# Feed-forward phase: where the vector engine waits for the clearing of the accumulator

A Trainium2 kernel in raw Bass, reviewed for correctness before it was run.

## The reference

~~~python
import numpy as np
import jax
import jax.numpy as jnp
def _softmax(x, axis=-1):
    return jax.nn.softmax(x, axis=axis)
def _gelu(x):
    return jax.nn.gelu(x, approximate=True)
def _silu(x):
    return jax.nn.silu(x)
def _sigmoid(x):
    return jax.nn.sigmoid(x)
def _layernorm(x, axis=-1, eps=1e-05):
    m = jnp.mean(x, axis=axis, keepdims=True)
    v = jnp.var(x, axis=axis, keepdims=True)
    return (x - m) / jnp.sqrt(v + eps)
def _scatter_add(tgt, idx, src, axis=0):
    return tgt.at[idx].add(src)
def _segment_sum(src, seg, n):
    return jax.ops.segment_sum(src, seg, n)
kernel_name = 'mk_sandwich_d2_jaxref_r4_243eb2'
def setup_inputs(seed: int=0):
    np.random.seed(seed)
    _w = jnp.asarray
    def _L0_attn_setup():
        import jax, jax.numpy as jnp
        import numpy as np
        import math
        H = 512
        NH = 16
        HD = H // NH
        THETA = 10000.0
        def rotate_half(x):
            x1, x2 = (x[..., :HD // 2], x[..., HD // 2:])
            return jnp.concatenate((-x2, x1), axis=-1)
        def rope_tables(seq_len, dtype):
            inv_freq = 1.0 / THETA ** (np.arange(0, HD, 2, dtype=np.float32) / HD)
            t = np.arange(seq_len, dtype=np.float32)
            freqs = np.einsum('i,j->ij', t, inv_freq)
            emb = np.concatenate((freqs, freqs), axis=-1)
            return (jnp.asarray(np.cos(emb), dtype), jnp.asarray(np.sin(emb), dtype))
        key = jax.random.key(seed)
        ks = jax.random.split(key, 5)
        B, S = (2, 512)
        scale = 1.0 / math.sqrt(H)
        return {'hidden_states': jax.random.normal(ks[0], (B, S, H), jnp.float32), 'Wq': jax.random.normal(ks[1], (H, H), jnp.float32) * scale, 'Wk': jax.random.normal(ks[2], (H, H), jnp.float32) * scale, 'Wv': jax.random.normal(ks[3], (H, H), jnp.float32) * scale, 'Wo': jax.random.normal(ks[4], (H, H), jnp.float32) * scale}
    _L0_attn_in = _L0_attn_setup()
    def _L0_ffn_setup():
        import jax, jax.numpy as jnp
        import numpy as np
        DIM_IN = 512
        DIM_HIDDEN = 2048
        key = jax.random.key(seed)
        k_x, k_g, k_u, k_d = jax.random.split(key, 4)
        s_in = 1.0 / np.sqrt(DIM_IN)
        s_hid = 1.0 / np.sqrt(DIM_HIDDEN)
        x = jax.random.normal(k_x, (4, 512, DIM_IN), dtype=jnp.float32)
        w_gate = jax.random.uniform(k_g, (DIM_HIDDEN, DIM_IN), jnp.float32, -s_in, s_in)
        w_up = jax.random.uniform(k_u, (DIM_HIDDEN, DIM_IN), jnp.float32, -s_in, s_in)
        w_down = jax.random.uniform(k_d, (DIM_IN, DIM_HIDDEN), jnp.float32, -s_hid, s_hid)
        return {'x': x, 'w_gate': w_gate, 'w_up': w_up, 'w_down': w_down}
    _L0_ffn_in = _L0_ffn_setup()
    def _L1_attn_setup():
        import jax, jax.numpy as jnp
        import numpy as np
        EPS = 1e-06
        H, NOPE, ROPE, VD = (16, 128, 64, 128)
        QHD = NOPE + ROPE
        SCALE = QHD ** (-0.5)
        THETA = 10000.0
        def rmsnorm(x, w):
            x32 = x.astype(jnp.float32)
            var = jnp.mean(x32 * x32, axis=-1, keepdims=True)
            return (w * (x32 * jax.lax.rsqrt(var + EPS))).astype(x.dtype)
        def rope_cos_sin(seq_len):
            inv_freq = 1.0 / THETA ** (jnp.arange(0, ROPE, 2, dtype=jnp.float32) / ROPE)
            t = jnp.arange(seq_len, dtype=jnp.float32)
            freqs = jnp.outer(t, inv_freq)
            emb = jnp.concatenate([freqs, freqs], -1)
            return (jnp.cos(emb), jnp.sin(emb))
        def rotate_half(x):
            x1, x2 = (x[..., :x.shape[-1] // 2], x[..., x.shape[-1] // 2:])
            return jnp.concatenate([-x2, x1], axis=-1)
        key = jax.random.key(seed)
        ks = jax.random.split(key, 6)
        B, S, D = (2, 512, 512)
        return {'hidden_states': jax.random.normal(ks[0], (B, S, D), jnp.float32), 'q_a_w': jax.random.normal(ks[1], (384, D), jnp.float32) * 0.02, 'q_a_ln_w': jnp.ones((384,), jnp.float32), 'q_b_w': jax.random.normal(ks[2], (H * QHD, 384), jnp.float32) * 0.02, 'kv_a_w': jax.random.normal(ks[3], (128 + ROPE, D), jnp.float32) * 0.02, 'kv_a_ln_w': jnp.ones((128,), jnp.float32), 'kv_b_w': jax.random.normal(ks[4], (H * (NOPE + VD), 128), jnp.float32) * 0.02, 'o_w': jax.random.normal(ks[5], (D, H * VD), jnp.float32) * 0.02}
    _L1_attn_in = _L1_attn_setup()
    def _L1_ffn_setup():
        import jax, jax.numpy as jnp
        import numpy as np
        GROUP_SIZE = 64
        def ternary_quant(w_fp32, g=GROUP_SIZE):
            w = w_fp32.astype(jnp.bfloat16)
            w_g = w.reshape(-1, g)
            scale = jnp.clip(jnp.mean(jnp.abs(w_g), axis=-1, keepdims=True), 1e-08, None)
            q = jnp.clip(jnp.round(w_g / scale), -1, 1)
            w_hat = (q * scale).reshape(w.shape)
            return w + jax.lax.stop_gradient(w_hat - w)
        def rms_norm(x):
            eps = jnp.finfo(x.dtype).eps.astype(jnp.float32)
            xf = x.astype(jnp.float32)
            inv = jax.lax.rsqrt(jnp.mean(xf * xf, axis=-1, keepdims=True) + eps)
            return (xf * inv).astype(x.dtype)
        key = jax.random.key(seed)
        k1, k2, k3 = jax.random.split(key, 3)
        B, S, D = (2, 512, 512)
        H = 4 * D
        x = jax.random.normal(k1, (B, S, D), dtype=jnp.float32).astype(jnp.bfloat16)
        w_gate_up = jax.random.normal(k2, (2 * H, D), dtype=jnp.float32) * 0.02
        w_proj = jax.random.normal(k3, (D, H), dtype=jnp.float32) * 0.02
        return {'x': x, 'w_gate_up': w_gate_up, 'w_proj': w_proj}
    _L1_ffn_in = _L1_ffn_setup()
    _d = {'L0_attn_hidden_states': _L0_attn_in['hidden_states'], 'L0_attn_Wq': _L0_attn_in['Wq'], 'L0_attn_Wk': _L0_attn_in['Wk'], 'L0_attn_Wv': _L0_attn_in['Wv'], 'L0_attn_Wo': _L0_attn_in['Wo'], 'L0_ffn_w_gate': _L0_ffn_in['w_gate'], 'L0_ffn_w_up': _L0_ffn_in['w_up'], 'L0_ffn_w_down': _L0_ffn_in['w_down'], 'L1_attn_q_a_w': _L1_attn_in['q_a_w'], 'L1_attn_q_a_ln_w': _L1_attn_in['q_a_ln_w'], 'L1_attn_q_b_w': _L1_attn_in['q_b_w'], 'L1_attn_kv_a_w': _L1_attn_in['kv_a_w'], 'L1_attn_kv_a_ln_w': _L1_attn_in['kv_a_ln_w'], 'L1_attn_kv_b_w': _L1_attn_in['kv_b_w'], 'L1_attn_o_w': _L1_attn_in['o_w'], 'L1_ffn_w_gate_up': _L1_ffn_in['w_gate_up'], 'L1_ffn_w_proj': _L1_ffn_in['w_proj']}
    _x0 = _d['L0_attn_hidden_states']
    _d['L0_attn_hidden_states'] = jax.random.normal(jax.random.fold_in(jax.random.key(seed), 1), (2, 1024, 512), dtype=_x0.dtype)
    del _x0
    return _d
def reference(L0_attn_hidden_states, L0_attn_Wq, L0_attn_Wk, L0_attn_Wv, L0_attn_Wo, L0_ffn_w_gate, L0_ffn_w_up, L0_ffn_w_down, L1_attn_q_a_w, L1_attn_q_a_ln_w, L1_attn_q_b_w, L1_attn_kv_a_w, L1_attn_kv_a_ln_w, L1_attn_kv_b_w, L1_attn_o_w, L1_ffn_w_gate_up, L1_ffn_w_proj):
    def _L0_attn_ref(hidden_states, Wq, Wk, Wv, Wo):
        import jax, jax.numpy as jnp
        import numpy as np
        import math
        H = 512
        NH = 16
        HD = H // NH
        THETA = 10000.0
        def rotate_half(x):
            x1, x2 = (x[..., :HD // 2], x[..., HD // 2:])
            return jnp.concatenate((-x2, x1), axis=-1)
        def rope_tables(seq_len, dtype):
            inv_freq = 1.0 / THETA ** (np.arange(0, HD, 2, dtype=np.float32) / HD)
            t = np.arange(seq_len, dtype=np.float32)
            freqs = np.einsum('i,j->ij', t, inv_freq)
            emb = np.concatenate((freqs, freqs), axis=-1)
            return (jnp.asarray(np.cos(emb), dtype), jnp.asarray(np.sin(emb), dtype))
        B, S, _ = hidden_states.shape
        def proj(W):
            y = jnp.einsum('bsh,oh->bso', hidden_states, W)
            return y.reshape(B, S, NH, HD).transpose(0, 2, 1, 3)
        q, k, v = (proj(Wq), proj(Wk), proj(Wv))
        cos, sin = rope_tables(S, hidden_states.dtype)
        cos, sin = (cos[None, None], sin[None, None])
        q = q * cos + rotate_half(q) * sin
        k = k * cos + rotate_half(k) * sin
        scores = jnp.einsum('bhqd,bhkd->bhqk', q, k) / math.sqrt(HD)
        causal = jnp.triu(jnp.ones((S, S), bool), k=1)
        scores = jnp.where(causal, -jnp.inf, scores)
        attn = jax.nn.softmax(scores, axis=-1)
        out = jnp.einsum('bhqk,bhkd->bhqd', attn, v)
        out = out.transpose(0, 2, 1, 3).reshape(B, S, H)
        return jnp.einsum('bsh,oh->bso', out, Wo)
    def _L0_ffn_ref(x, w_gate, w_up, w_down):
        import jax, jax.numpy as jnp
        import numpy as np
        DIM_IN = 512
        DIM_HIDDEN = 2048
        gate = jnp.einsum('bsd,hd->bsh', x, w_gate)
        up = jnp.einsum('bsd,hd->bsh', x, w_up)
        gated = jax.nn.silu(gate) * up
        return jnp.einsum('bsh,dh->bsd', gated, w_down)
    def _L1_attn_ref(hidden_states, q_a_w, q_a_ln_w, q_b_w, kv_a_w, kv_a_ln_w, kv_b_w, o_w):
        import jax, jax.numpy as jnp
        import numpy as np
        EPS = 1e-06
        H, NOPE, ROPE, VD = (16, 128, 64, 128)
        QHD = NOPE + ROPE
        SCALE = QHD ** (-0.5)
        THETA = 10000.0
        def rmsnorm(x, w):
            x32 = x.astype(jnp.float32)
            var = jnp.mean(x32 * x32, axis=-1, keepdims=True)
            return (w * (x32 * jax.lax.rsqrt(var + EPS))).astype(x.dtype)
        def rope_cos_sin(seq_len):
            inv_freq = 1.0 / THETA ** (jnp.arange(0, ROPE, 2, dtype=jnp.float32) / ROPE)
            t = jnp.arange(seq_len, dtype=jnp.float32)
            freqs = jnp.outer(t, inv_freq)
            emb = jnp.concatenate([freqs, freqs], -1)
            return (jnp.cos(emb), jnp.sin(emb))
        def rotate_half(x):
            x1, x2 = (x[..., :x.shape[-1] // 2], x[..., x.shape[-1] // 2:])
            return jnp.concatenate([-x2, x1], axis=-1)
        B, S, D = hidden_states.shape
        q_a = hidden_states @ q_a_w.T
        q = rmsnorm(q_a, q_a_ln_w) @ q_b_w.T
        q = q.reshape(B, S, H, QHD).transpose(0, 2, 1, 3)
        q_nope, q_pe = (q[..., :NOPE], q[..., NOPE:])
        ckv_full = hidden_states @ kv_a_w.T
        ckv, k_pe_raw = (ckv_full[..., :128], ckv_full[..., 128:])
        kv = rmsnorm(ckv, kv_a_ln_w) @ kv_b_w.T
        kv = kv.reshape(B, S, H, NOPE + VD).transpose(0, 2, 1, 3)
        k_nope, v = (kv[..., :NOPE], kv[..., NOPE:])
        k_pe = k_pe_raw.reshape(B, 1, S, ROPE)
        cos, sin = rope_cos_sin(S)
        cos, sin = (cos[None, None], sin[None, None])
        q_pe = q_pe * cos + rotate_half(q_pe) * sin
        k_pe = k_pe * cos + rotate_half(k_pe) * sin
        query = jnp.concatenate([q_nope, q_pe], -1)
        key_s = jnp.concatenate([k_nope, jnp.broadcast_to(k_pe, (B, H, S, ROPE))], -1)
        scores = jnp.einsum('bhqd,bhkd->bhqk', query, key_s) * SCALE
        causal = jnp.tril(jnp.ones((S, S), bool))
        scores = jnp.where(causal[None, None], scores, -jnp.inf)
        probs = jax.nn.softmax(scores.astype(jnp.float32), axis=-1).astype(query.dtype)
        attn = jnp.einsum('bhqk,bhkd->bhqd', probs, v)
        attn = attn.transpose(0, 2, 1, 3).reshape(B, S, H * VD)
        return attn @ o_w.T
    def _L1_ffn_ref(x, w_gate_up, w_proj):
        import jax, jax.numpy as jnp
        import numpy as np
        GROUP_SIZE = 64
        def ternary_quant(w_fp32, g=GROUP_SIZE):
            w = w_fp32.astype(jnp.bfloat16)
            w_g = w.reshape(-1, g)
            scale = jnp.clip(jnp.mean(jnp.abs(w_g), axis=-1, keepdims=True), 1e-08, None)
            q = jnp.clip(jnp.round(w_g / scale), -1, 1)
            w_hat = (q * scale).reshape(w.shape)
            return w + jax.lax.stop_gradient(w_hat - w)
        def rms_norm(x):
            eps = jnp.finfo(x.dtype).eps.astype(jnp.float32)
            xf = x.astype(jnp.float32)
            inv = jax.lax.rsqrt(jnp.mean(xf * xf, axis=-1, keepdims=True) + eps)
            return (xf * inv).astype(x.dtype)
        wq_gu = ternary_quant(w_gate_up)
        gu = jnp.einsum('bsd,hd->bsh', x, wq_gu)
        gate, up = jnp.split(gu, 2, axis=-1)
        h = jax.nn.silu(gate) * up
        hn = rms_norm(h)
        wq_p = ternary_quant(w_proj)
        return jnp.einsum('bsh,dh->bsd', hn, wq_p)
    x = L0_attn_hidden_states
    x = x + _layernorm(_L0_attn_ref(_layernorm(x, axis=-1), L0_attn_Wq, L0_attn_Wk, L0_attn_Wv, L0_attn_Wo), axis=-1)
    x = x + _layernorm(_L0_ffn_ref(_layernorm(x, axis=-1), L0_ffn_w_gate, L0_ffn_w_up, L0_ffn_w_down), axis=-1)
    x = x + _layernorm(_L1_attn_ref(_layernorm(x, axis=-1), L1_attn_q_a_w, L1_attn_q_a_ln_w, L1_attn_q_b_w, L1_attn_kv_a_w, L1_attn_kv_a_ln_w, L1_attn_kv_b_w, L1_attn_o_w), axis=-1)
    x = x + _layernorm(_L1_ffn_ref(_layernorm(x, axis=-1), L1_ffn_w_gate_up, L1_ffn_w_proj), axis=-1)
    return x
_drawn_inputs = setup_inputs
def setup_inputs(seed=0):
    import zlib
    import numpy as np
    out = dict(_drawn_inputs(seed))
    spreads = {'L1_attn_q_a_ln_w': (1.0, 0.2), 'L1_attn_kv_a_ln_w': (1.0, 0.2)}
    factors = {}
    for name, (base, spread) in spreads.items():
        noise = np.random.default_rng([zlib.crc32(name.encode()), seed]).standard_normal(out[name].shape)
        drawn = base * np.exp(spread * noise) if base else spread * noise
        out[name] = jnp.asarray(drawn.astype(out[name].dtype))
    for name, factor in factors.items():
        out[name] = (out[name] * factor).astype(out[name].dtype)
    return out
~~~

## The kernel before

This version passed the check below.

Parts that the change does not touch are left out, as marked.

~~~python
from contextlib import ExitStack
import numpy as np
import concourse.bass as bass
from concourse import mybir
F32 = mybir.dt.float32
F32R = mybir.dt.float32r
BF16 = mybir.dt.bfloat16
ACT = mybir.ActivationFunctionType
ALU = mybir.AluOpType
AX = mybir.AxisListType
P = 128
D = 512
KT = D // P
B, S = 2, 1024
TB = S // P
NT = B * TB
SPAN = 512
QT = SPAN // P
EPS_LN = 1e-5
MASKED = -1e30
NH = 16
GROUP_HEADS = 4
HD0 = D // NH
HALF0 = HD0 // 2
HID = 4 * D
HG = 256
NG = HID // HG
NOPE, ROPE, VD, LAT, QL = 128, 64, 128, 128, 384
QHD = NOPE + ROPE
HALF1 = ROPE // 2
EPS_RMS = 1e-6
SCALE0, SCALE1 = float(HD0) ** -0.5, float(QHD) ** -0.5
EPS_F32 = float(np.finfo(np.float32).eps)
GROUP = 64
THREE = [(0, 0), (0, 1), (1, 0)]
# ... lines 36 to 39 left out
class Mem:
    def __init__(self, nc, ctx, tag, sems):
        self.nc, self.ctx, self.tag, self.sems = nc, ctx, tag, sems
    def sb(self, name, shape, dt=F32, side="left"):
        return self.ctx.enter_context(self.nc.sbuf_tensor(f"{self.tag}_{name}", shape, dt, side=side))
    def ps(self, name, shape, dt=F32):
        return self.ctx.enter_context(self.nc.psum_tensor(f"{self.tag}_{name}", shape, dt))
    def sem(self, name):
        handle = self.nc.alloc_semaphore(name=f"{self.tag}_{name}")
# ... lines 49 to 52 left out
def constants(nc, m, ident, ident_bf, mask_bf):
    mask = m.sb("mask", [P, P])
    zeroed, made = m.sem("zeroed"), m.sem("made")
    with nc.Block() as block:
        @block.gpsimd
        def _(pool):
            nc.gpsimd.memset(ident[:, :], 0.0).then_inc(zeroed, 1)
            nc.gpsimd.memset(mask[:, :], 0.0).then_inc(zeroed, 1)
            pool.wait_ge(zeroed, 2)
            nc.gpsimd.affine_select(out=ident[:, :], in_=ident[:, :], compare_op=ALU.not_equal, fill=1.0,
                                    base=0, pattern=[[-1, P]], channel_multiplier=1).then_inc(made, 1)
# ... lines 64 to 69 left out
def transpose_weights(nc, m, ident, jobs, loads, stores=()):
    RING = 4
# ... lines 72 to 117 left out
def norm_transposed(nc, m, ident, src, tiles, xT_hl, loads=()):
    x = m.sb("x", [P, tiles, D])
    RING, LAG = 4, 2
# ... lines 121 to 197 left out
def residual(nc, m, tiles, src, dst, y_of):
    RING, LAG = 4, 2
# ... lines 200 to 258 left out
def project_residual_norm(nc, m, ident, tiles, src, dst, oT, WoT_hl, xT_hl, loads):
    RING = 4
# ... lines 261 to 416 left out
def front_layer0(nc, m, ident, src, weights, rope, qk_dram, v_dram, v32_dram):
    XR = 4
# ... lines 419 to 628 left out
HEADS = B * NH
GROUPS = HEADS // GROUP_HEADS
STACKS = 4
LAG = 3
RING0 = LAG + 3
QW = 3 * HD0
KW = QW + 2
UNITS = [(0, (0, 1)), (0, (2, 3)), (1, (0, 1)), (1, (2, 3)), (1, (4, 5)), (1, (6, 7))]
U = len(UNITS)
FIRST, LAST = -2 * U, HEADS * U + LAG + 1
MAX_PARTS = [(t, c) for t in range(TB) for c in range(0, (t + 1) * P, SPAN)]
# ... lines 640 to 938 left out
SCORES_AT = [[[0], [1, 2], [3], []], [[0, 1], [], [2], [], [3], [], [], []]]
OUTPUTS_AT = [[[], [], [0, 1], [2, 3]], [[0], [1], [2], [3], [], [], [], []]]
# ... lines 941 to 977 left out
WORK = 3
# ... lines 979 to 991 left out
def each_turn(eng, turns, units, run):
# ... lines 993 to 999 left out
    run(numbered(first, {k: 0 for k in start}), 0)
    with eng.Fori(0, turns - 1) as it:
        run(numbered(body, {k: start[k] + it * per[k] for k in start}), it)
    done = turns - 1
    run(numbered(last_events(units), {k: start[k] + done * per[k] for k in start}), done)
def attention_layer1(nc, m, ident, ident_bf, mask, src, out):
    HB = 2
    units = 2 * HB
    turns = NH // HB
    RPT = 3
    S_AHEAD = 2
# ... lines 1011 to 1035 left out
    staged = m.sem("staged")
    zeroed = m.sem("zeroed")
    ones_set = m.sem("ones_set")
    passed = m.sem("passed")
# ... lines 1040 to 1044 left out
    def ring(n, s):
        return (n + QT * s) % RPT
    head_of = lambda it, h: it * HB + h
    block = m.ctx.enter_context(nc.Block())
    @block.sync
# ... lines 1050 to 1065 left out
    def _(pe):
        pe.sem_inc(values_done, RPT)
        def run(events, it):
            for kind, h, s, n, seen in events:
                hp = h % 2
# ... lines 1071 to 1073 left out
                if kind == "X":
                    if n < 2:
                        if n == 0:
                            pe.wait_ge(wabs_loaded[hp], 16 * (it * (HB // 2) + h // 2 + 1))
                        steps = [(j, a, b) for j in range(3) for a, b in THREE]
                        for i, (j, a, b) in enumerate(steps):
# ... lines 1080 to 1082 left out
                    else:
                        if n == 2:
                            pe.wait_ge(staged, head_of(it, h) + 1)
                        for i in range(QT):
                            last = pe.transpose(work[:, slot, i * P:(i + 1) * P],
# ... lines 1088 to 1126 left out
                elif kind == "Y":
                    pe.wait_ge(o_read, seen["O"] + 1)
                    if s == 0 and n == 0:
                        pe.wait_ge(wov_loaded[hp], 16 * (it * (HB // 2) + h // 2 + 1))
                    for i, (a, b) in enumerate(THREE):
                        last = pe.matmul(work[:, slot, :], oT_hl[:, s, a, n * P:(n + 1) * P], wov[:, hp, b, :],
# ... lines 1133 to 1136 left out
    def _(act):
        act.sem_inc(exp_done, S_AHEAD)
        def run(events, it):
            for kind, h, s, n, seen in events:
                hp, slot = h % 2, seen.get("slot")
# ... lines 1142 to 1166 left out
    def _(dve):
        for i in range(WORK):
            dve.sem_inc(work_free[i], 1)
        dve.sem_inc(o_read, 1)
        nc.vector.memset(out[:, :, :], 0.0).then_inc(zeroed, 1)
        dve.wait_ge(zeroed, 1)
        def run(events, it):
            for kind, h, s, n, seen in events:
                hp, slot = h % 2, seen.get("slot")
# ... lines 1176 to 1191 left out
                elif kind == "X" and n < 2:
                    cols = slice(n * SPAN, (n + 1) * SPAN)
                    dve.wait_ge(x_high, 2 * head_of(it, h) + n + 1)
                    nc.vector.tensor_tensor(qa_hl[:, hp, 1, cols], work[:, slot, :], f32(qa_hl[:, hp, 0, cols]),
                                            ALU.subtract).then_inc(work_free[slot], 1)
# ... lines 1197 to 1214 left out
    def _(pool):
        nc.gpsimd.memset(ones[:, :], 1.0).then_inc(ones_set, 1)
        pool.wait_ge(ones_set, 1)
        def pool_wait(sem, value):
            wait(pool, sem, value)
            pool.sem_inc(passed, 1)
        def run(events, it):
            for kind, h, s, n, seen in events:
                if kind == "G":
                    for i in range(WORK):
                        pool_wait(work_full[i], seen[i])
                    x = src["qpe"][:, :, bass.ds(head_of(it, h) * ROPE, ROPE)]
                    nc.gpsimd.tensor_tensor(q_stage[:, :, 0:ROPE], x, ones[:, :, None].to_broadcast([P, TB, ROPE]),
                                            ALU.mult).then_inc(copied, 1)
# ... lines 1229 to 1232 left out
HT = HG // P
SPANS = NT // QT
WBANKS = 3 * HT
TURN_CHUNKS = 12
NGR = D // GROUP
WB, RATIO = 4, 2
# ... lines 1239 to 1273 left out
def each_group(eng, run, quantise, finish=False):
# ... lines 1275 to 1284 left out
    per = count(body)
    with eng.Fori(1, NG // 2 - 1) as it:
        run(numbered(body, {k: at[k] + (it - 1) * per[k] for k in kinds}), it)
    done = NG // 2 - 1
    run(numbered(tail, {k: at[k] + (done - 1) * per[k] for k in kinds}), done)
# ... lines 1290 to 1294 left out
def feed_forward(nc, m, ident, xT_hl, acc, gate, up, down, raw, ternary=None, chunks=None, rows=None):
    PARTS = 1 if ternary is not None else 2
    pairs = [(0, 0), (1, 0)] if ternary is not None else [(0, 0), (1, 0), (0, 1)]
    WC = KT * HG
# ... lines 1299 to 1320 left out
            "cast_done", "total_done", "scale_done", "inverse_made", "ratio_done", "lower_done",
            "level_done", "l_step", "quant_done"))
        chunk_loaded, quant_stored = ([m.sem(f"{n}{i}") for i in range(2)] for n in ("chunk_loaded", "quant_stored"))
    if rows is not None:
        x, z = m.sb("x", [P, 2, QT, D]), m.sb("z", [P, QT, D])
        ones, eps2 = m.sb("ones", [P, 1]), m.sb("eps2", [P, 1])
        stats, mv = m.sb("stats", [P, 2, QT, 6]), m.sb("mv", [P, 2, QT, 2])
        var, root, rstd, shift = (m.sb(n, [P, 2, QT]) for n in ("var", "root", "rstd", "shift"))
        (ones_set, summed, stats_done, mv_done, var_done, root_done, rstd_done, shift_done, z_done, sum_done, sum_last) = (
            m.sem(n) for n in ("ones_set", "summed", "stats_done", "mv_done", "var_done", "root_done", "rstd_done",
                               "shift_done", "z_done", "sum_done", "sum_last"))
        x_loaded = [m.sem(f"x_loaded{i}") for i in range(2)]
        row_stored = [m.sem(f"row_stored{t}") for t in range(QT)]
        row_sums = lambda u: wbank[:, u % 2, 0:2 * QT].bitcast(F32)
    loaded = [m.sem(f"loaded{i}") for i in range(2)]
    zeroed = m.sem("zeroed")
    w_full = m.sem("w_full")
    w_high = m.sem("w_high")
    w_read = m.sem("w_read")
    g_full, u_full = m.sem("g_full"), m.sem("u_full")
    silu_done = m.sem("silu_done")
    hid_done = m.sem("hid_done")
    h_high = m.sem("h_high")
    h_low = m.sem("h_low")
    y_full = m.sem("y_full")
    y_read = m.sem("y_read")
    squared, sq_added = m.sem("squared"), m.sem("sq_added")
    def blocks(half, i):
        w, sub = divmod(i, HT)
        if w < 2:
            tile = raw[:, half, w, :].rearrange("p (h d) -> p h d", h=HT)
            return [tile[:, sub, c * P:(c + 1) * P] for c in range(KT)]
        tile = raw[:, half, 2, :].rearrange("p (o c) -> p o c", o=KT)
        return [tile[:, o, sub * P:(sub + 1) * P] for o in range(KT)]
    def turned_to(half, part, i):
        w, sub = divmod(i, HT)
        if w < 2:
            return wT[:, half, part, w, :].rearrange("p (c h) -> p c h", c=KT)[:, :, sub * P:(sub + 1) * P]
        return wT[:, half, part, 2, sub * D:(sub + 1) * D].rearrange("p (c h) -> p c h", c=KT)
    def bank_view(i):
        return wbank[:, i % 2, 0:SPAN].rearrange("p (c h) -> p c h", c=KT)
    in_groups = lambda x: x.rearrange("p (n g) -> p n g", g=GROUP)
    per_group = lambda x: x[:, :, None].to_broadcast([P, NGR, GROUP])
    block = m.ctx.enter_context(nc.Block())
    @block.sync
    def _(sp):
        def load(g, half):
            sp.wait_ge(w_full, WBANKS * (g - 1))
            for dst, src in group_loads(raw, g, half, gate, up, down):
                sp.dma_start(dst, src).then_inc(loaded[half], 16)
        def load_chunk(c):
            wait(sp, cast_done, c - 1)
            sp.dma_start(chunk[:, c % 2, :], chunks[c][0]).then_inc(chunk_loaded[c % 2], 16)
        def store_chunk(c):
            sp.wait_ge(quant_done, c + 1 + WB)
            sp.dma_start(chunks[c][1], quant[:, c % 2, :]).then_inc(quant_stored[c % 2], 16)
        for half in range(2):
            sp.sem_inc(loaded[half], 48)
        if chunks is None:
            with sp.Fori(1, NG // 2) as i:
                for half in range(2):
                    load(2 * i + half, half)
            if rows is not None:
                src, dst = rows
                def load_rows(u):
                    wait(sp, sum_done, QT * (u - 1))
                    sp.dma_start(x[:, u % 2], src[u * SPAN:(u + 1) * SPAN, :].rearrange("(t p) d -> p t d", p=P)
                                 ).then_inc(x_loaded[u % 2], 16)
                load_rows(0)
                load_rows(1)
                for u in range(SPANS):
                    for t in range(QT):
                        if u < SPANS - 1:
                            sp.wait_ge(sum_done, u * QT + t + 1)
                        else:
                            sp.wait_ge(sum_last, t + 1)
                        n = u * QT + t
                        sp.dma_start(dst[n * P:(n + 1) * P, :], z[:, t, :]).then_inc(row_stored[t], 16)
                    if u + 2 < SPANS:
                        load_rows(u + 2)
                for t in range(QT):
                    sp.wait_ge(row_stored[t], 16 * SPANS)
        else:
            for g in range(2, NG + 2):
                first = (g - 2) * TURN_CHUNKS // 2
                for c in range(first, first + TURN_CHUNKS // 2):
                    load_chunk(c)
                    if c >= 5:
                        store_chunk(c - 5)
                    if g < NG and c == first + 2:
                        load(g, g % 2)
            for c in range(len(chunks) - 5, len(chunks)):
                store_chunk(c)
            for i in range(2):
                sp.wait_ge(quant_stored[i], 16 * (len(chunks) // 2 + 1))
    def load_count(it, half):
        return 48 if it is None else 48 * (it + 1 + half)
    @block.tensor
    def _(pe):
        pe.sem_inc(y_full, 1)
        def run(events, it):
            for kind, half, a, b, seen in events:
                if kind == "W":
                    to = 1 - half
                    if a == 0:
                        pe.wait_ge(loaded[to], load_count(it, half))
                    pe.wait_ge(w_read, seen["W"] + 1)
                    for c, blk in enumerate(blocks(to, a)):
                        last = pe.transpose(wbank[:, a % 2, c * P:(c + 1) * P], blk, turn_ident[:, :])
                    last.then_inc(w_full, 1)
                elif kind == "H":
                    if a == 0 and b == 0:
                        pe.wait_ge(w_read, seen["W"] + 2)
                    pe.wait_ge(hid_done, seen["H"] + 1)
                    for bank, w, full in ((gbank, 0, g_full), (ubank, 1, u_full)):
                        steps = [(c, xa, wa) for c in range(KT) for xa, wa in pairs]
                        for n, (c, xa, wa) in enumerate(steps):
                            last = pe.matmul(bank[:, b, :], wT[:, half, wa, w, c * HG + b * P:c * HG + (b + 1) * P],
                                             xT_hl[:, xa, c, a * SPAN:(a + 1) * SPAN], start=(n == 0),
                                             stop=(n == len(steps) - 1))
                        last.then_inc(full, 1)
                elif kind == "D":
                    if b == 0:
                        pe.wait_ge(h_low, seen["K"] + HT)
                    pe.wait_ge(y_read, seen["D"] + 1)
                    steps = [(ht, ha, wa) for ht in range(HT) for ha, wa in pairs]
                    for n, (ht, ha, wa) in enumerate(steps):
                        last = pe.matmul(ybank[:, b % 2, :], h_hl[:, a % 2, ht, ha, b * P:(b + 1) * P],
                                         wT[:, half, wa, 2, ht * D:(ht + 1) * D],
                                         start=(n == 0), stop=(n == len(steps) - 1))
                    last.then_inc(y_full, 1)
                elif kind == "R":
                    pe.wait_ge(sq_added, seen["K"] + 1)
                    pe.wait_ge(w_read, NG * WBANKS + 2)
                    pe.wait_ge(ones_set, 2)
                    wait(pe, var_done, half - 1)
                    for t in range(QT):
                        tok = (half * QT + t) * P
                        last = pe.matmul(row_sums(half)[:, t:t + 1], squares[:, tok:tok + P], ones[:, :],
                                         start=True, stop=True)
                    last.then_inc(summed, 1)
        each_group(pe, run, chunks is not None, rows is not None)
    @block.scalar
    def _(act):
        if ternary is not None:
            act.sem_inc(w_read, 2)
        def run(events, it):
            for kind, half, a, b, seen in events:
                if kind == "W":
                    act.wait_ge(w_full, seen["W"] + 1)
                    nc.scalar.copy(turned_to(1 - half, 0, a), bank_view(a)
                                   ).then_inc(w_high if ternary is None else w_read, 1)
                elif kind == "H":
                    act.wait_ge(g_full, seen["H"] + 1)
                    nc.scalar.activation(silu[:, b, :], gbank[:, b, :], ACT.Silu).then_inc(silu_done, 1)
                elif kind == "K":
                    act.wait_ge(hid_done, seen["K"] + 1 + HT)
                    if ternary is not None:
                        act.wait_ge(sq_added, seen["K"] + 1)
                        nc.scalar.activation(sq[:, :], hid[:, b, :], ACT.Square).then_inc(squared, 1)
                    wait(act, y_full, seen["D"] + 1 - (b + 1) * QT // HT)
                    nc.scalar.copy(h_hl[:, a % 2, b, 0, :], hid[:, b, :]).then_inc(h_high, 1)
                elif kind == "A":
                    act.wait_ge(chunk_loaded[b % 2], 8 * seen["A"] + (16 - 8 * (b % 2)))
                    act.wait_ge(quant_done, seen["A"] + 1)
                    nc.scalar.copy(wb[:, b % WB, :], chunk[:, b % 2, :]).then_inc(cast_done, 1)
                elif kind == "Q":
                    act.wait_ge(var_done, half + 1)
                    nc.scalar.activation(root[:, half % 2, :], var[:, half % 2, :], ACT.Sqrt, bias=eps2[:, 0:1]
                                         ).then_inc(root_done, 1)
                elif kind == "Z":
                    act.wait_ge(shift_done, half + 1)
                    wait(act, row_stored[b], 16 * half)
                    nc.scalar.activation(z[:, b, :], acc[:, half * QT + b, :], ACT.Identity,
                                         bias=shift[:, half % 2, b:b + 1], scale=rstd[:, half % 2, b:b + 1]
                                         ).then_inc(z_done, 1)
        each_group(act, run, chunks is not None, rows is not None)
    @block.vector
    def _(dve):
        if ternary is None:
            dve.sem_inc(w_read, 2)
        else:
            dve.sem_inc(h_low, HT)
        dve.sem_inc(hid_done, HT)
        dve.sem_inc(y_read, 2)
        dve.wait_ge(zeroed, 1)
        if rows is not None:
            nc.vector.memset(ones[:, :], 1.0).then_inc(ones_set, 1)
            nc.vector.memset(eps2[:, :], EPS_LN * EPS_F32).then_inc(ones_set, 1)
        def run(events, it):
            for kind, half, a, b, seen in events:
                if kind == "W" and ternary is None:
                    dve.wait_ge(w_high, seen["W"] + 1)
                    nc.vector.tensor_tensor(turned_to(1 - half, 1, a), bank_view(a), f32(turned_to(1 - half, 0, a)),
                                            ALU.subtract).then_inc(w_read, 1)
                elif kind == "H":
                    dve.wait_ge(silu_done, seen["H"] + 1)
                    dve.wait_ge(u_full, seen["H"] + 1)
                    dve.wait_ge(h_low, seen["H"] + 1)
                    nc.vector.tensor_tensor(hid[:, b, :], silu[:, b, :], ubank[:, b, :], ALU.mult
                                            ).then_inc(hid_done, 1)
                elif kind == "K" and ternary is not None:
                    dve.wait_ge(h_high, seen["K"] + 1)
                    nc.vector.tensor_tensor(h_hl[:, a % 2, b, 1, :], hid[:, b, :], f32(h_hl[:, a % 2, b, 0, :]),
                                            ALU.subtract).then_inc(h_low, 1)
                elif kind == "D":
                    dve.wait_ge(y_full, seen["D"] + 1 + 1)
                    y = acc[:, a * QT + b, :]
                    nc.vector.tensor_tensor(y, y, ybank[:, b % 2, :], ALU.add).then_inc(y_read, 1)
                elif kind == "B":
                    dve.wait_ge(cast_done, seen["B"] + 1)
                    nc.vector.tensor_reduce(total[:, :], in_groups(wb[:, b % WB, :]), AX.X, ALU.add,
                                            apply_absolute_value=True).then_inc(total_done, 1)
                elif kind == "C":
                    dve.wait_ge(total_done, seen["C"] + 1)
                    nc.vector.tensor_scalar(scale[:, b % WB, :], total[:, :], 1.0 / GROUP, 1e-8, ALU.mult, ALU.max
                                            ).then_inc(scale_done, 1)
                elif kind == "E":
                    dve.wait_ge(scale_done, seen["E"] + 1)
                    dve.wait_ge(ratio_done, seen["E"] + 1)
                    nc.vector.reciprocal(inverse[:, :], scale[:, b % WB, :]).then_inc(inverse_made, 1)
                elif kind == "L":
                    dve.wait_ge(ratio_done, seen["L"] + 2)
                    dve.wait_ge(level_done, seen["L"] + 1)
                    nc.vector.tensor_scalar(lower[:, :], ratio[:, b % RATIO, :], -0.5, None, ALU.is_lt
                                            ).then_inc(lower_done, 1)
                elif kind == "M":
                    dve.wait_ge(lower_done, seen["M"] + 1)
                    dve.wait_ge(l_step, 2 * seen["M"] + 2)
                    nc.vector.scalar_tensor_tensor(out=level[:, :], in0=ratio[:, b % RATIO, :], scalar=0.5,
                                                   in1=lower[:, :], op0=ALU.is_gt, op1=ALU.subtract
                                                   ).then_inc(level_done, 1)
                elif kind == "S":
                    par = half % 2
                    dve.wait_ge(y_read, seen["D"] + 2)
                    nc.vector.bn_stats(stats[:, par, b, :], acc[:, half * QT + b, :]).then_inc(stats_done, 1)
                    dve.wait_ge(stats_done, seen["S"] + 1)
                    nc.vector.bn_aggr(mv[:, par, b, :], stats[:, par, b, :]).then_inc(mv_done, 1)
                elif kind == "V":
                    par = half % 2
                    dve.wait_ge(summed, half + 1)
                    dve.wait_ge(mv_done, QT * (half + 1))
                    nc.vector.scalar_tensor_tensor(out=var[:, par, :], in0=row_sums(half), scalar=EPS_LN / HID,
                                                   in1=mv[:, par, :, 1], op0=ALU.mult, op1=ALU.add).then_inc(var_done, 1)
                elif kind == "I":
                    par = half % 2
                    dve.wait_ge(root_done, half + 1)
                    wait(dve, z_done, QT * (half - 1))
                    nc.vector.reciprocal(rstd[:, par, :], root[:, par, :]).then_inc(rstd_done, 1)
                    dve.wait_ge(rstd_done, half + 1)
                    nc.vector.scalar_tensor_tensor(out=shift[:, par, :], in0=mv[:, par, :, 0], scalar=-1.0,
                                                   in1=rstd[:, par, :], op0=ALU.mult, op1=ALU.mult
                                                   ).then_inc(shift_done, 1)
                elif kind == "Z" and half == SPANS - 1:
                    dve.wait_ge(z_done, seen["Z"] + 1)
                    dve.wait_ge(x_loaded[half % 2], 16 * (half // 2 + 1))
                    nc.vector.tensor_tensor(z[:, b, :], z[:, b, :], x[:, half % 2, b, :], ALU.add).then_inc(sum_last, 1)
        each_group(dve, run, chunks is not None, rows is not None)
        dve.wait_ge(y_read, NG * NT + 2)
    @block.gpsimd
    def _(pool):
        if ternary is None:
            pool.sem_inc(h_low, HT)
        else:
            pool.sem_inc(sq_added, 1)
            nc.gpsimd.memset(squares[:, :], 0.0).then_inc(squared, 1)
            pool.wait_ge(squared, 1)
        nc.gpsimd.memset(acc[:, :, :], 0.0).then_inc(zeroed, 1)
        if chunks is not None:
            pool.sem_inc(quant_done, WB)
            for i in range(2):
                pool.sem_inc(quant_stored[i], 16)
            pool.sem_inc(ratio_done, 1)
            pool.sem_inc(level_done, 1)
            pool.sem_inc(l_step, 2)
        def run(events, it):
            for kind, half, a, b, seen in events:
                if kind == "K" and ternary is not None:
                    pool.wait_ge(squared, seen["K"] + 2)
                    tok = slice(a * SPAN, (a + 1) * SPAN)
                    nc.gpsimd.tensor_tensor(squares[:, tok], squares[:, tok], sq[:, :], ALU.add).then_inc(sq_added, 1)
                elif kind == "K":
                    pool.wait_ge(h_high, seen["K"] + 1)
                    nc.gpsimd.tensor_tensor(h_hl[:, a % 2, b, 1, :], hid[:, b, :], f32(h_hl[:, a % 2, b, 0, :]),
                                            ALU.subtract).then_inc(h_low, 1)
                elif kind == "E":
                    pool.wait_ge(inverse_made, seen["E"] + 1)
                    pool.wait_ge(quant_done, seen["E"] + 1 + WB - RATIO)
                    nc.gpsimd.tensor_tensor(in_groups(ratio[:, b % RATIO, :]), in_groups(wb[:, b % WB, :]),
                                            per_group(inverse), ALU.mult).then_inc(ratio_done, 1)
                elif kind == "M":
                    r = ratio[:, b % RATIO, :]
                    pool.wait_ge(level_done, seen["M"] + 2)
                    nc.gpsimd.tensor_tensor(in_groups(r), in_groups(level[:, :]), per_group(scale[:, b % WB]), ALU.mult
                                            ).then_inc(l_step, 1)
                    pool.wait_ge(l_step, 2 * seen["M"] + 3)
                    nc.gpsimd.tensor_tensor(r, r, wb[:, b % WB, :], ALU.subtract).then_inc(l_step, 1)
                    pool.wait_ge(l_step, 2 * seen["M"] + 4)
                    pool.wait_ge(quant_stored[b % 2], 8 * seen["M"] + (16 - 8 * (b % 2)))
                    nc.gpsimd.tensor_tensor(quant[:, b % 2, :], wb[:, b % WB, :], r, ALU.add).then_inc(quant_done, 1)
                elif kind == "Z" and half < SPANS - 1:
                    pool.wait_ge(z_done, seen["Z"] + 1)
                    pool.wait_ge(x_loaded[half % 2], 16 * (half // 2 + 1))
                    nc.gpsimd.tensor_tensor(z[:, b, :], z[:, b, :], x[:, half % 2, b, :], ALU.add).then_inc(sum_done, 1)
        each_group(pool, run, chunks is not None, rows is not None)
def bank_part(cols, parts=1):
    if parts == 1:
        return lambda bank: bank[:, 0:cols]
    return lambda bank: bank[:, 0:cols].rearrange("p (c r) -> p c r", c=parts)
def residual_and_weights(nc, m, ident, src, dst, acc, w, waT, wpT, wabs_dram, wov_dram):
    RING, LAG, HEADS, AHEAD, LEAD = 4, 2, 4, 2, 6
    x = m.sb("x", [P, 2 * QT, D])
    z = m.sb("z", [P, RING, D])
    stats, mv = m.sb("stats", [P, RING, 6]), m.sb("mv", [P, RING, 2])
    std, rstd = m.sb("std", [P, RING]), m.sb("rstd", [P, RING])
    eps = m.sb("eps", [P, 1])
    qa, kva = m.sb("qa", [P, 3, D]), m.sb("kva", [P, 2, D])
    qp = m.sb("qp", [P, NH // 2, QL])
    q_nope = m.sb("q_nope", [P, NH, QL])
    k_b, v_b = m.sb("k_b", [P, NH, LAT]), m.sb("v_b", [P, NH, LAT])
    ow = m.sb("ow", [P, 2, KT, HEADS * P])
    owT = m.sb("owT", [P, RING, D])
    wabs = m.sb("wabs", [P, 2, 2, 3, LAT], F32R)
    wov = m.sb("wov", [P, 2, 2, D], F32R)
    bank = m.ps("bank", [P, RING, SPAN])
    abank, vbank = m.ps("abank", [P, 2, SPAN]), m.ps("vbank", [P, 2, SPAN])
    jobs = [([(qa[:, i, c * P:(c + 1) * P], i * P) for i in range(3)] + [(kva[:, 0, c * P:(c + 1) * P], 3 * P)],
             bank_part(SPAN), waT[:, 0, c, 0:SPAN], waT[:, 1, c, 0:SPAN]) for c in range(KT)]
    jobs.append(([(kva[0:ROPE, 1, c * P:(c + 1) * P], c * ROPE) for c in range(KT)], bank_part(KT * ROPE, KT),
                 waT[:, 0, :, SPAN:SPAN + ROPE], waT[:, 1, :, SPAN:SPAN + ROPE]))
    jobs += [([(qp[:, 4 * g + i, j * P:(j + 1) * P], i * P) for i in range(4)], bank_part(SPAN),
              wpT[:, 0, j, g * SPAN:(g + 1) * SPAN], wpT[:, 1, j, g * SPAN:(g + 1) * SPAN])
             for j in range(3) for g in range(2)]
    J = len(jobs)
    x_loaded = [m.sem(f"x_loaded{i}") for i in range(2)]
    x_stored = [m.sem(f"x_stored{i}") for i in range(RING)]
    down_loaded, pe_loaded, kb_loaded, vb_loaded = (m.sem(n) for n in ("down_loaded", "pe_loaded", "kb_loaded", "vb_loaded"))
    q_loaded = [m.sem(f"q_loaded{i}") for i in range(NH // HEADS)]
    ow_loaded = [m.sem(f"ow_loaded{i}") for i in range(NH // HEADS)]
    (eps_set, stats_done, mv_done, std_done, rstd_done, z_done, sum_done) = (m.sem(n) for n in (
        "eps_set", "stats_done", "mv_done", "std_done", "rstd_done", "z_done", "sum_done"))
    turned, job_high, job_low, ow_copied = (m.sem(n) for n in ("turned", "job_high", "job_low", "ow_copied"))
    a_full, v_full, a_high, v_high, a_low, v_low = (m.sem(n) for n in (
        "a_full", "v_full", "a_high", "v_high", "a_low", "v_low"))
    a_stored, v_stored = ([m.sem(f"{n}{i}") for i in range(2)] for n in ("a_stored", "v_stored"))
    with nc.Block() as block:
        @block.sync
        def _(sp):
            def load_rows(g):
                wait(sp, sum_done, QT * (g - 1))
                sp.dma_start(x[:, g % 2 * QT:(g % 2 + 1) * QT, :],
                             src[g * SPAN:(g + 1) * SPAN, :].rearrange("(t p) d -> p t d", p=P)).then_inc(x_loaded[g % 2], 16)
            def store_rows(g):
                for t in range(g * QT, (g + 1) * QT):
                    sp.wait_ge(sum_done, t + 1)
                    sp.dma_start(dst[t * P:(t + 1) * P, :], z[:, t % RING, :]).then_inc(x_stored[t % RING], 16)
            def load_q(i):
                sp.dma_start(q_nope[:, i * HEADS:(i + 1) * HEADS, :], w["q_nope"][:, i * HEADS:(i + 1) * HEADS, :]
                             ).then_inc(q_loaded[i], 16)
            def load_ow(i):
                wait(sp, turned, J + HEADS * (i - 1) if i >= 2 else 0)
                sp.dma_start(ow[:, i % 2], w["ow"][:, :, i * HEADS * P:(i + 1) * HEADS * P]).then_inc(ow_loaded[i], 16)
            def store_head(h):
                sp.wait_ge(a_low, h + 1)
                sp.dma_start(wabs_dram[h], f32(wabs[:, h % 2])).then_inc(a_stored[h % 2], 16)
                sp.wait_ge(v_low, h + 1)
                sp.dma_start(wov_dram[h], f32(wov[:, h % 2])).then_inc(v_stored[h % 2], 16)
            sp.dma_start(qa[:, :, :], w["qa"]).then_inc(down_loaded, 16)
            sp.dma_start(kva[:, 0, :], w["kva"][0]).then_inc(down_loaded, 16)
            sp.dma_start(kva[0:ROPE, 1, :], w["kva"][1]).then_inc(down_loaded, 16)
            load_rows(0)
            for e in range(2):
                sp.dma_start(qp[e * ROPE:(e + 1) * ROPE], w["qp"][e]).then_inc(pe_loaded, 16)
            load_rows(1)
            load_q(0)
            load_ow(0)
            store_rows(0)
            load_rows(2)
            sp.dma_start(k_b[:, :, :], w["k_b"]).then_inc(kb_loaded, 16)
            store_rows(1)
            load_rows(3)
            sp.dma_start(v_b[:, :, :], w["v_b"]).then_inc(vb_loaded, 16)
            load_q(1)
            load_ow(1)
            store_rows(2)
            store_rows(3)
            load_q(2)
            for h in range(NH):
                store_head(h)
                if h == 1:
                    load_ow(2)
                    load_q(3)
# ... lines 1713 to 1838 left out
def latent_operands(nc, m, ident, xT_hl, waT, wpT, norm_w, rope, out, stores=()):
    WA = QL + LAT + ROPE
    HW = WA // 2
# ... lines 1842 to 2010 left out
def two_layers(nc, a, out):
# ... lines 2012 to 2021 left out
    def dram(name, shape, dt=F32):
        return nc.dram_tensor(name, shape, dt, kind="Internal").ap()
# ... lines 2024 to 2130 left out
_INS = ['L0_attn_hidden_states', 'L0_attn_Wq', 'L0_attn_Wk', 'L0_attn_Wv', 'L0_attn_Wo', 'L0_ffn_w_gate',
# ... lines 2132 to 2139 left out
def kernel(**inputs):
# ... lines 2141 to 2147 left out
    aps = {n: nc.dram_tensor(f"in_{n}", x.shape, mybir.dt.from_np(x.dtype), kind="ExternalInput").ap()
           for n, x in host.items()}
    out = nc.dram_tensor("out_0", (B, S, D), F32, kind="ExternalOutput").ap()
# ... lines 2151 to 2154 left out
~~~

## The change

The feed-forward phase clears `acc` on GpSimd and adds each down-projection bank into it on the vector engine. The vector engine used to wait for that clear before its first compute instruction, although nothing reads `acc` before the first "D" addition. The change moves the wait to the first "D" event of the peeled first turn. Weight splitting, the SiLU product and the low-part subtraction can then overlap the memset.

~~~diff
--- before.py
+++ after.py
@@ -1502,9 +1502,8 @@
         else:
             dve.sem_inc(h_low, HT)
         dve.sem_inc(hid_done, HT)
         dve.sem_inc(y_read, 2)
-        dve.wait_ge(zeroed, 1)
         if rows is not None:
             nc.vector.memset(ones[:, :], 1.0).then_inc(ones_set, 1)
             nc.vector.memset(eps2[:, :], EPS_LN * EPS_F32).then_inc(ones_set, 1)
         def run(events, it):
@@ -1523,8 +1522,10 @@
                     dve.wait_ge(h_high, seen["K"] + 1)
                     nc.vector.tensor_tensor(h_hl[:, a % 2, b, 1, :], hid[:, b, :], f32(h_hl[:, a % 2, b, 0, :]),
                                             ALU.subtract).then_inc(h_low, 1)
                 elif kind == "D":
+                    if isinstance(it, int) and it == 0 and half == 0 and a == 0 and b == 0:
+                        dve.wait_ge(zeroed, 1)
                     dve.wait_ge(y_full, seen["D"] + 1 + 1)
                     y = acc[:, a * QT + b, :]
                     nc.vector.tensor_tensor(y, y, ybank[:, b % 2, :], ALU.add).then_inc(y_read, 1)
                 elif kind == "B":
~~~

## The check

The check is the build for the chip, then a run in the instruction-level simulator with its race detector on. The run must end, and the outputs must be finite and agree with the reference within bounds. The ways it can end:

A. it passes
B. a data race: two accesses to the same memory (SBUF, PSUM or DRAM) that nothing orders, a PSUM bank conflict among them
C. a semaphore race: a wait that different increments can meet, or an increment or clear that is not ordered with a wait and can change what the wait sees
D. deadlock or hang: instructions wait on each other for ever, whether the build finds the cycle, the simulator stops, or the run times out
E. NaN or inf turns up in an output or on the way
F. wrong values: finite, but they differ from the reference by more than the check allows
G. a read of memory that was never written or still holds another tile's data, or an access out of bounds
H. the build refuses the kernel: no space, an operand or instruction that the hardware rules do not allow, or a check of the builder such as low-precision accumulation
I. the chip stops the program with an error

## The review, before the run

**Does the moved wait fire?** HID = 2048 and HG = 256, so NG = 8 and there are four turns. The visible loop `eng.Fori(1, NG // 2 - 1)` covers turns 1 and 2, and the tail runs with `done = 3`. Turn 0 is therefore peeled in the elided lines.

It must carry the integer 0. `load_count(None, 1)` would give 48 where the second load of half 0 needs 96, so `None` can only belong to the lead-in of "W" events. `wait_ge(y_read, NG * NT + 2)` leaves no room for dummy "D" events. The first "D" is group 0, span 0, tile 0, so the condition matches once, before any access of `acc`. Inside `Fori` the `isinstance` test stops a comparison on a register value.

**acc.** GpSimd memsets it with `.then_inc(zeroed, 1)`. The vector engine waits before its first addition and stays in order afterwards. "S" on DVE and "Z" on ACT come later through `y_read` and `shift_done`. Safe.

**ones and eps2.** They may now be written while the memsets run. They are separate tensors, and PE waits `ones_set` for 2. Safe.

**hid, h_hl, ybank, wT.** Their waits (`silu_done`, `u_full`, `h_low`, `h_high`, `y_full`, `w_high`) are unchanged. No cycle appears, because GpSimd's memsets wait for nothing from the vector engine.

**squared, in the ternary call.** This place deserves the least trust. The semaphore has two producers. GpSimd runs:

`pool.sem_inc(sq_added, 1)`
`nc.gpsimd.memset(squares[:, :], 0.0).then_inc(squared, 1)`
`pool.wait_ge(squared, 1)`

ACT increments the same semaphore in "K" with `nc.scalar.activation(sq[:, :], hid[:, b, :], ACT.Square).then_inc(squared, 1)`.

The GpSimd wait for 1 is meant for the memset. It is sound only if ACT's first increment cannot arrive before that wait is met.

In the old code one chain ensured this. GpSimd passed `wait_ge(squared, 1)`, then its `acc` memset raised `zeroed`. DVE passed `wait_ge(zeroed, 1)`, ran "H" and raised `hid_done`. Only then could ACT's "K" pass `wait_ge(hid_done, seen["K"] + 1 + HT)`, which is 3 for K0.

In the new code, ACT's K0 needs two things:
- `hid_done >= 3`: 2 from the initial `sem_inc` and 1 from DVE's H0. H0 waits `silu_done` (ACT), `u_full` (PE) and `h_low` (DVE's own). None of these comes from GpSimd.
- `sq_added >= 1`: GpSimd's `sem_inc` supplies it, but that stands before the memset.

The moved wait cannot help. D0 on PE needs `h_low` from DVE's "K", which needs `h_high`, which ACT issues after that first Square. The first Square therefore always precedes D0 and no longer depends on `zeroed`.

The memset's increment and ACT's first increment are thus unordered, and either can raise `squared` from 0 to 1 and meet `pool.wait_ge(squared, 1)`. Weight transposes and matmuls probably make ACT later in practice, but nothing orders it.

**Are the values still right?** Very likely. Before its first add GpSimd waits `squared >= 2`. ACT's second Square waits `sq_added >= 2`, so 2 means the memset plus the first Square. `squares` and `sq` therefore have no data race, and the numerics are unchanged. The fault is in the semaphore, and a detector that checks which increments can meet a wait should report it.

**Other shared semaphores.** `quant_stored` is raised by GpSimd and by SP's DMAs, but SP first waits on `quant_done` from GpSimd, so it stays ordered. The layer-0 call has `ternary is None` and does not use `squared`.

A 0.17, B 0.04, C 0.75, D 0.01, E 0.01, F 0.01, G 0.005, H 0.004, I 0.001.
Forecast: C

## The result

The version failed with a semaphore race.

~~~text
SemaphoreRace: Activation (I-23224) increments semaphore 145:f1f_squared from 1 to 2 and is not ordered after Pool (I-24466)'s wait for it >= 1, which can be met by Pool (I-24464) (incremented it to 1) and also by this update: on hardware the wait may pass after either.
~~~

## The repair

A later version passed the same check. Against the failing version:

~~~diff
--- before.py
+++ after.py
@@ -1327,19 +1327,19 @@
         stats, mv = m.sb("stats", [P, 2, QT, 6]), m.sb("mv", [P, 2, QT, 2])
         var, root, rstd, shift = (m.sb(n, [P, 2, QT]) for n in ("var", "root", "rstd", "shift"))
         (ones_set, summed, stats_done, mv_done, var_done, root_done, rstd_done, shift_done, z_done, sum_done, sum_last) = (
             m.sem(n) for n in ("ones_set", "summed", "stats_done", "mv_done", "var_done", "root_done", "rstd_done",
                                "shift_done", "z_done", "sum_done", "sum_last"))
         x_loaded = [m.sem(f"x_loaded{i}") for i in range(2)]
         row_stored = [m.sem(f"row_stored{t}") for t in range(QT)]
         row_sums = lambda u: wbank[:, u % 2, 0:2 * QT].bitcast(F32)
     loaded = [m.sem(f"loaded{i}") for i in range(2)]
-    zeroed = m.sem("zeroed")
+    zeroed, cleared = m.sem("zeroed"), m.sem("cleared")
     w_full = m.sem("w_full")
     w_high = m.sem("w_high")
     w_read = m.sem("w_read")
     g_full, u_full = m.sem("g_full"), m.sem("u_full")
     silu_done = m.sem("silu_done")
     hid_done = m.sem("hid_done")
     h_high = m.sem("h_high")
     h_low = m.sem("h_low")
     y_full = m.sem("y_full")
@@ -1578,32 +1578,32 @@
                     nc.vector.tensor_tensor(z[:, b, :], z[:, b, :], x[:, half % 2, b, :], ALU.add).then_inc(sum_last, 1)
         each_group(dve, run, chunks is not None, rows is not None)
         dve.wait_ge(y_read, NG * NT + 2)
     @block.gpsimd
     def _(pool):
         if ternary is None:
             pool.sem_inc(h_low, HT)
         else:
             pool.sem_inc(sq_added, 1)
-            nc.gpsimd.memset(squares[:, :], 0.0).then_inc(squared, 1)
-            pool.wait_ge(squared, 1)
+            nc.gpsimd.memset(squares[:, :], 0.0).then_inc(cleared, 1)
+            pool.wait_ge(cleared, 1)
         nc.gpsimd.memset(acc[:, :, :], 0.0).then_inc(zeroed, 1)
         if chunks is not None:
             pool.sem_inc(quant_done, WB)
             for i in range(2):
                 pool.sem_inc(quant_stored[i], 16)
             pool.sem_inc(ratio_done, 1)
             pool.sem_inc(level_done, 1)
             pool.sem_inc(l_step, 2)
         def run(events, it):
             for kind, half, a, b, seen in events:
                 if kind == "K" and ternary is not None:
-                    pool.wait_ge(squared, seen["K"] + 2)
+                    pool.wait_ge(squared, seen["K"] + 1)
                     tok = slice(a * SPAN, (a + 1) * SPAN)
                     nc.gpsimd.tensor_tensor(squares[:, tok], squares[:, tok], sq[:, :], ALU.add).then_inc(sq_added, 1)
                 elif kind == "K":
                     pool.wait_ge(h_high, seen["K"] + 1)
                     nc.gpsimd.tensor_tensor(h_hl[:, a % 2, b, 1, :], hid[:, b, :], f32(h_hl[:, a % 2, b, 0, :]),
                                             ALU.subtract).then_inc(h_low, 1)
                 elif kind == "E":
                     pool.wait_ge(inverse_made, seen["E"] + 1)
                     pool.wait_ge(quant_done, seen["E"] + 1 + WB - RATIO)
~~~

## Which parts matter

Each of these was run through the same check:

- only the part of the repair at lines 1336 to 1336 (from `zeroed = m.sem("zeroed")`) of the failing version: failed with a semaphore race, as before
- only the part of the repair at lines 1600 to 1600 (from `pool.wait_ge(squared, seen["K"] + 2)`) of the failing version: read memory that it had not written, or went out of bounds ("RuntimeError: Attempt to read data for sbuf tensor f1f_sq (id: 198) accessed memory that's potentially conflicting with /   - l1a1_wabs (line 44, ")
- the repair without its part at lines 1587 to 1588 (from `nc.gpsimd.memset(squares[:, :], 0.0).then_inc(squared, 1)`) of the failing version: read memory that it had not written, or went out of bounds ("RuntimeError: Attempt to read data for sbuf tensor f1f_sq (id: 198) accessed memory that's potentially conflicting with /   - l1a1_wabs (line 44, ")
- the repair without its part at lines 1600 to 1600 (from `pool.wait_ge(squared, seen["K"] + 2)`) of the failing version: deadlocked ("DeadlockException: Deadlock detected! / simulate(): machine quiescent with 22 timeline(s) still parked — deadlock: /   core 0 I-21610: parked on SemWait { wait: SyncWait { sync_type: semaphore, id: 143, ant_name: Some("f1f_h_low"), wait_mode: sem_ge_imm, wait_value: Some(4), wait_reg: None }, receive_overhead_ns: 12 }")

## Why

In the ternary call the semaphore `squared` has two producers. GpSimd raises it with `nc.gpsimd.memset(squares[:, :], 0.0).then_inc(squared, 1)`. ACT raises it in every "K" with `nc.scalar.activation(sq[:, :], hid[:, b, :], ACT.Square).then_inc(squared, 1)`. GpSimd's `pool.wait_ge(squared, 1)` is meant for the memset, but any single increment satisfies it.

Before the change an indirect chain kept ACT away:
- GpSimd passed its wait, and only then issued the `acc` memset that raises `zeroed`.
- DVE passed `dve.wait_ge(zeroed, 1)` before "H".
- The first "H" took `hid_done` from HT = 2 to 3.
- ACT's first "K" waits `hid_done` for 0 + 1 + 2 = 3.

The change moves DVE's wait to the first "D". DVE's first "H" then waits only on `silu_done`, `u_full` and `h_low`, none of which comes from GpSimd here. ACT's wait `sq_added >= 1` is met by `pool.sem_inc(sq_added, 1)`, which stands before the memset.

The moved wait comes too late to help. PE's first "D" needs `h_low`, which DVE raises in "K" after `h_high`, and ACT issues `h_high` after its first Square.

The message fits. The only wait on `squared` for 1 in the failing version is the setup wait, since the "K" waits start at 2. The Pool update to 1 is the memset, and ACT's update "from 1 to 2" is its first Square. In this run the memset came first, but nothing orders the two.

The repair gives the memset its own semaphore, `cleared`, and makes the setup wait use it. Each wait on `squared` or `cleared` now has one producer. Because `squared` no longer contains the memset's increment, the "K" wait drops from `seen["K"] + 2` to `seen["K"] + 1`. This is a cure: the add still follows the memset through `cleared`, and the matching Square through `squared`.

The runs show that the pieces belong together:
- Declaring `cleared` alone leaves the race as it was.
- Lowering the threshold alone, or with only the declaration, lets the memset's increment meet the first add's wait for 1. GpSimd then reads `f1f_sq` before ACT has written it.
- Without the lower threshold the run deadlocks. In code order, GpSimd's first "K" waits `squared >= 2` before the add that would raise `sq_added` to 2. ACT's first Square has brought `squared` to 1, and its second "K" waits `sq_added >= 2` before the second Square. `h_low` therefore stops at 2 + 1 = 3, which agrees with the parked wait for 4.

All the printed parts of the repair are needed. The moved `zeroed` wait stays and is not itself at fault: the passing version keeps it.

The evidence does not settle whether ACT's increment could ever come first in time. It also does not say which engine's wait the `f1f_h_low` line belongs to.

## On a chip

By the code shown, probably only the checker objects. If the setup wait passed on ACT's increment, GpSimd would go on to clear `acc`, a different buffer, and its first add still waits for `squared >= 2`, which needs both the memset and the first Square, because the second Square waits for that add. The tool states that on hardware the wait may pass after either; no chip run is shown.

## The review in hindsight

The review forecast C and named the semaphore, the wait and both producers that the tool then reported. The deciding step was to ask what else the removed line had ordered: "In the old code one chain ensured this." It followed `zeroed` through DVE's "H" and `hid_done` to ACT's first Square, with the count of 3, although the diff touches neither GpSimd nor ACT.

The second step that mattered was to test whether the new position restores the order: "The first Square therefore always precedes D0 and no longer depends on `zeroed`." Checking only that the wait still precedes the vector engine's accesses of `acc` would have missed this fault.

It also separated the semaphore fault from the data. It argued that the first add's wait for 2 still means the memset plus the first Square, so it expected neither B nor F. The deadlock in the run without the lower threshold shows the same coupling of `squared` and `sq_added`. One gap had no effect: under "Other shared semaphores" it leaves out `level_done`, which GpSimd raises at setup and DVE in "M". That order runs through `ratio_done` and not through `zeroed`, so the change does not touch it.

## What to carry to other kernels

When a wait is moved later or removed, list everything it ordered through other engines, and not only the buffer it is named after. For each semaphore with increments from two engines, ask of every wait which increments can meet it, and what keeps the unintended one back. Giving each producer its own semaphore removes the doubt about which of them met a wait, but every threshold that counted the old increment must change with it, and whatever relied on both increments must still be ordered after both: here the halves alone gave an early read in one case and a deadlock in the other.
